# A change to a kernel

A Trainium2 kernel in raw Bass. Each change is traced through the code before it is run; then its result is given, and at the end why.

## The inputs

From the reference program:

~~~python
kernel_name = 'mk_conv_seq_d1_conv_nchw512_04e874'
_drawn_inputs = setup_inputs
def setup_inputs(seed: int = 0):
    np.random.seed(seed)
    _w = jnp.asarray
    def _rec_inputs():
        import jax
        import jax.numpy as jnp
        _gk = jax.random.key(seed)
        x = 7.22e-05 + 1 * jax.random.normal(jax.random.fold_in(_gk, 1), (16, 512, 32, 32), jnp.float32)
        return x
    x = _rec_inputs()
    def _L0_conv_setup():
        import jax, jax.numpy as jnp
        import numpy as np
        NUM_GROUPS = 32
        EPS = 1e-06
        def group_norm(x, gamma, beta):
            B, C, H, W = x.shape
            xg = x.reshape(B, NUM_GROUPS, C // NUM_GROUPS, H, W)
            mean = xg.mean(axis=(2, 3, 4), keepdims=True)
            var = xg.var(axis=(2, 3, 4), keepdims=True)
            xn = ((xg - mean) * jax.lax.rsqrt(var + EPS)).reshape(B, C, H, W)
            return xn * gamma[None, :, None, None] + beta[None, :, None, None]
        def conv1x1(x, w, b):
            return jnp.einsum('bchw,oc->bohw', x, w) + b[None, :, None, None]
        key = jax.random.key(seed)
        B, C, H, W = (16, 512, 32, 32)
        ks = jax.random.split(key, 12)
        s = 1.0 / np.sqrt(C)
        return {'x': jax.random.normal(ks[0], (B, C, H, W), dtype=jnp.float32), 'gn_gamma': jnp.ones((C,), dtype=jnp.float32), 'gn_beta': jnp.zeros((C,), dtype=jnp.float32), 'wq': jax.random.normal(ks[1], (C, C), dtype=jnp.float32) * s, 'bq': jnp.zeros((C,), dtype=jnp.float32), 'wk': jax.random.normal(ks[2], (C, C), dtype=jnp.float32) * s, 'bk': jnp.zeros((C,), dtype=jnp.float32), 'wv': jax.random.normal(ks[3], (C, C), dtype=jnp.float32) * s, 'bv': jnp.zeros((C,), dtype=jnp.float32), 'wp': jax.random.normal(ks[4], (C, C), dtype=jnp.float32) * s, 'bp': jnp.zeros((C,), dtype=jnp.float32)}
    _L0_conv_all = _L0_conv_setup()
    _L0_conv_in = {k: v for k, v in _L0_conv_all.items() if k in ('gn_gamma', 'gn_beta', 'wq', 'bq', 'wk', 'bk', 'wv', 'bv', 'wp', 'bp', )}
    del _L0_conv_all
    return {
        "x": x,
        "L0_conv_gn_gamma": _L0_conv_in["gn_gamma"],
        "L0_conv_gn_beta": _L0_conv_in["gn_beta"],
        "L0_conv_wq": _L0_conv_in["wq"],
        "L0_conv_bq": _L0_conv_in["bq"],
        "L0_conv_wk": _L0_conv_in["wk"],
        "L0_conv_bk": _L0_conv_in["bk"],
        "L0_conv_wv": _L0_conv_in["wv"],
        "L0_conv_bv": _L0_conv_in["bv"],
        "L0_conv_wp": _L0_conv_in["wp"],
        "L0_conv_bp": _L0_conv_in["bp"],
    }
def setup_inputs(seed=0):
    import zlib
    import numpy as np
    out = dict(_drawn_inputs(seed))
    spreads = {'L0_conv_gn_gamma': (1.0, 0.551),
     'L0_conv_gn_beta': (0.0, 0.1),
     'L0_conv_bq': (0.0, 0.8),
     'L0_conv_bk': (0.0, 0.8),
     'L0_conv_bv': (0.0, 0.1),
     'L0_conv_bp': (0.0, 0.1)}
    factors = {}
    for name, (base, spread) in spreads.items():
        noise = np.random.default_rng([zlib.crc32(name.encode()), seed]).standard_normal(out[name].shape)
        drawn = base * np.exp(spread * noise) if base else spread * noise
        out[name] = jnp.asarray(drawn.astype(out[name].dtype))
    for name, factor in factors.items():
        out[name] = (out[name] * factor).astype(out[name].dtype)
    return out
~~~

## The kernel

This version passes the check below. Parts that the changes do not touch are left out, as marked.

~~~python
from contextlib import ExitStack
import numpy as np
import concourse.bass as bass
from concourse import mybir
F32 = mybir.dt.float32
F32R = mybir.dt.float32r
ALU = mybir.AluOpType
ACT = mybir.ActivationFunctionType
AX = mybir.AxisListType
GAMMA, BETA, BQ, BK, BV, BP = range(6)
LEFT = {name: n for n, name in enumerate(("A11", "A12", "A22", "S1", "S2", "S3", "S4"))}
RAW = {made: n + 1 for n, made in enumerate((
    ("W11", 0), ("W22", 0), ("W11", 1), ("S3", 0), ("S1", 0), ("S2", 0), ("W21", 0), ("S4", 0),
    ("W22", 1), ("S3", 1), ("S1", 1), ("S2", 1), ("W21", 1), ("S4", 1)))}
SPLIT = {name: n + 1 for n, name in enumerate((
    ("A11", 0), ("A22", 0), ("A11", 1), ("S3", 0), ("S1", 0), ("S2", 0), ("A12", 0), ("S4", 0),
    ("A22", 1), ("S3", 1), ("S2", 1), ("S1", 1), ("A12", 1), ("S4", 1)))}
PLAIN = {name: n for n, name in enumerate(("A11", "A12", "A22"))}
SUMS = {name: n for n, name in enumerate(("S1", "S2", "S3", "S4"))}
RIGHT = {name: n for n, name in enumerate(("T1", "T3", "T2", "T4"))}
def build(nc, x, wq, wk, wv, wpt, vecs, scratch, out):
    B, C, N = x.shape
    P = 128
    KC = C // P
    KH = KC // 2
    NT = N // P
    HN = N // 2
    HT = NT // 2
    GROUP = C // 32
    EPS = 1e-6
    SCALE = float(C) ** -0.5
    BN_OUT = 6
    Q = 32
    NQ = P // Q
    PAIRS = NT // 2
    GW = HN // 2
    WARM_UP = 5
    STAT_STEPS = 12
    LOWEST = -3.0e38
    def tile_of(n):
        return n // 2 + HT * (n % 2)
    def at_start(b):
        return isinstance(b, int) and b == 0
    ctx = ExitStack()
    with ctx:
        def sb(name, shape, dt=F32):
            return ctx.enter_context(nc.sbuf_tensor(name, shape, dt))
        def sem(name):
            return ctx.enter_context(nc.semaphore(name))
# ... lines 50 to 57 left out
        with ExitStack() as early:
            w_q, w_k, w_v, w_pt = [early.enter_context(nc.sbuf_tensor(n, [P, KC, C], F32))
                                   for n in ("w_q", "w_k", "w_v", "w_pt")]
            bias_dot = early.enter_context(nc.sbuf_tensor("bias_dot", [P, 3, C], F32))
# ... lines 62 to 65 left out
        blocks_in = sb("blocks_in", [P, 2, N])
        blocks_out = sb("blocks_out", [P, N])
        res = sb("res", [P, 2, HN])
        s1_buf = sb("s1_buf", [P, HN])
# ... lines 70 to 103 left out
        ps = ctx.enter_context(nc.psum_tensor("ps", [P, 8, HN], F32))
# ... lines 105 to 132 left out
        s_v = sem("s_v")
        s_vfree = sem("s_vfree")
        s_o = sem("s_o")
        s_whi = sem("s_whi")
        s_xhi = sem("s_xhi")
# ... lines 138 to 142 left out
        s_vhi = sem("s_vhi")
# ... lines 144 to 165 left out
        s_ptlo = sem("s_ptlo")
        s_vlo = sem("s_vlo")
        s_res = sem("s_res")
        m_dram = nc.dram_tensor("m_parts", (2, P, KC, C), F32, kind="Internal").ap()
        sums_dram = nc.dram_tensor("sum_parts", (2, P, KC, C), F32, kind="Internal").ap()
        block = ctx.enter_context(nc.Block())
        def image_rows(ap, b, chunk):
            return ap[bass.ds(b, 1), chunk * P:(chunk + 1) * P, :].rearrange("a p i -> p (a i)")
        def group_rows(ap, b, chunk, grp):
            rows = ap[bass.ds(b, 1), chunk * P:(chunk + 1) * P, :].rearrange("a p (s n) -> p (a s) n", s=2)
            return rows[:, :, grp * GW:(grp + 1) * GW]
        def by_half(ap):
            return ap.rearrange("p (s n) -> p s n", s=2)
        def half_of(buf, n):
            return buf[:, n // 2, n % 2 * HN:(n % 2 + 1) * HN]
        def left_all(operand, name, kk):
            at = (LEFT[name] * KH + kk) * GW
            return operand[:, :, at:at + GW]
        def left_tile(operand, name, kk, p):
            at = (LEFT[name] * KH + kk) * GW + p % 2 * P
            return operand[:, p // 2, at:at + P]
        def first_all(operand, chunk, half):
            at = (KC * half + chunk) * GW
            return operand[:, :, at:at + GW]
        def first_tile(operand, chunk, n):
            at = (KC * (n % 2) + chunk) * GW + n // 2 % 2 * P
            return operand[:, n // 2 // 2, at:at + P]
        def first_banks(n):
            at = n // 2 % 2 * 4 + n % 2 * 2
            return ps[:, at:at + 2, :].rearrange("p a i -> p (a i)")
        def right(xs, tvs, name, kk):
            if name in RIGHT:
                return tvs[:, RIGHT[name] * KH + kk, :]
            k, half = int(name[1]) - 1, int(name[2]) - 1
            return xs[:, KH * k + kk, half * HN:(half + 1) * HN]
        def pt_tile(operand, n):
            at = (n // 2 % 2 + 2 * (n % 2)) * P
            keys = operand[:, n // HT, :].rearrange("p (t i) -> p t i", t=NT)[:, :, at:at + P]
            return keys.rearrange("p t (q a) -> p t q a", a=Q)
        def fetched(n):
            return blocks_in[:, n % 2, :].rearrange("p (q t a) -> p t q a", q=NQ, t=NT)
        def pt_keys(operand, grp, j):
            return operand[:, grp, j * HN:(j + 1) * HN]
        def raw_of(name, kk):
            if name == "W21":
                return res[:, kk, :]
            if name in ("W11", "W22"):
                n = ("W11", "W22").index(name)
                return blocks_out[:, n * HN:(n + 1) * HN] if kk else (s1_buf, s125_buf)[n][:]
            return half_of(blocks_in if kk else prob, ("S1", "S3", "S2", "S4").index(name))
        def g_raw(name):
            return {"A11": res[:, 0, :], "A12": res[:, 1, :], "A21": s1_buf[:], "A22": s125_buf[:],
                    "S1": s125_buf[:], "S3": s1_buf[:], "S2": res[:, 0, :], "S4": res[:, 1, :]}[name]
        def g_block(part, name):
            if name == "A21":
                return up_lo[:, 1, (6 + part) * HN:(7 + part) * HN]
            return (g_hi, g_lo)[part][:, PLAIN[name], :]
        def u_left(part, name, k, kk):
            at = k * GW + kk * P
            if name in SUMS:
                return (ms_hi, ms_lo)[part][:, SUMS[name], at:at + P]
            return g_block(part, name)[:, at:at + P]
        def res_b(g):
            return half_of(blocks_in, g)
        def key_half(k, half):
            return x_in[:, k, half * HN:(half + 1) * HN]
        def t_raw(name, kk):
            return key_half(*{"T1": (kk, 0), "T3": (kk, 1), "T2": (KH + kk, 1), "T4": (KH + kk, 0)}[name])
        def bank_of(p, name):
            return ps[:, p % 2 * 4 + ("E11", "E12", "E21", "E22").index(name), :]
        @block.sync
        def _(sp):
            def spill(b, n):
                sp.wait_ge(s_blocks, NT * b + n + 1)
                blocks = blocks_out[:].rearrange("p (r t a) -> p r t a", r=NQ, t=NT)
                for q in range(NQ):
                    sp.dma_start(scratch[tile_of(n), :, :, q, :].rearrange("r b e -> b r e"),
                                 blocks[q * Q:(q + 1) * Q, :, :, :].rearrange("b r t a -> b r (t a)")
                                 ).then_inc(s_spill, 16)
            def fetch(b, n):
                sp.wait_ge(s_spill, 16 * NQ * (NT * b + n + 1))
                if n >= 2:
                    sp.wait_ge(s_ptlo, NT * b + n - 1)
                sp.dma_start(blocks_in[:, n % 2, :],
                             scratch[tile_of(n)].rearrange("r b q e -> (r b) (q e)")).then_inc(s_fetch, 16)
            def load_a(b, g):
                if g < 2:
                    sp.wait_ge(s_e21, PAIRS * b + PAIRS)
                else:
                    sp.wait_ge(s_out_a[g % 2], 16 * (2 * b + 1))
                sp.dma_start(by_half(res[:, g % 2, :]), group_rows(x, b, g, 0)).then_inc(s_res_a[g % 2], 16)
            def store_a(b, g):
                sp.wait_ge(s_res, 2 * KC * b + g + 1)
                sp.dma_start(group_rows(out, b, g, 0), by_half(res[:, g % 2, :])).then_inc(s_out_a[g % 2], 16)
            def load_b(b, g):
                if g == 0:
                    sp.wait_ge(s_ptlo, NT * b + NT)
                sp.dma_start(by_half(res_b(g)), group_rows(x, b, g, 1)).then_inc(s_res_b[g], 16)
            def store_b(b, g):
                sp.wait_ge(s_res, 2 * KC * b + KC + g + 1)
                sp.dma_start(group_rows(out, b, g, 1), by_half(res_b(g))).then_inc(s_out_b, 16)
            def body(b, has_next):
                if has_next:
                    sp.wait_ge(s_tlo, 8 * b + 8)
                    if at_start(b):
# ... lines 271 to 281 left out
                for n in range(NT):
# ... lines 283 to 286 left out
                    fetch(b, n)
                if has_next:
                    sp.wait_ge(s_v, NT * b + NT)
                    if at_start(b):
# ... lines 291 to 322 left out
            def root(b):
                pool.wait_ge(s_stat, STAT_STEPS * b + STAT_STEPS)
                nc.gpsimd.tensor_tensor(var_eps[:], var[:, 0:KC], eps[:], ALU.add).then_inc(s_var_eps, 1)
                pool.wait_ge(s_var_eps, b + 1)
                nc.gpsimd.tensor_tensor(rstd[:], var_eps[:], half_neg[:], ALU.pow).then_inc(s_rstd, 1)
# ... lines 328 to 338 left out
        def _(pe):
            def three(acc, left_hi, left_lo, right_hi, right_lo, start, stop, adds=False):
                nc.tensor.matmul(acc, left_hi, right_hi, start=start, stop=False, skip_group_check=adds)
                nc.tensor.matmul(acc, left_hi, right_lo, start=False, stop=False, skip_group_check=adds)
                return nc.tensor.matmul(acc, left_lo, right_hi, start=False, stop=stop, skip_group_check=adds)
            def u_product(b, kk, number, bank, left, rhs, start):
                for k in range(KH):
                    last = three(ps[:, 4 * kk + bank, :], u_left(0, left, k, kk), u_left(1, left, k, kk),
                                 right(x_hi, tv_hi, rhs, k), right(x_lo, tv_lo, rhs, k),
                                 start and k == 0, k == KH - 1, adds=not start)
                last.then_inc(s_up[number], 1)
            def results_out(b, bank):
                pe.wait_ge(s_res, 2 * KC * b - 2 * KC + bank + 1)
            def u1(b, kk):
                if kk == 0:
                    pe.wait_ge(s_xlo, KC * b + KC)
                results_out(b, 4 * kk + 1)
                u_product(b, kk, 1, 1, "A11", "B11", True)
            def u2(b, kk):
                u_product(b, kk, 2, 0, "A12", "B21", True)
            def u6(b, kk):
                if kk == 0:
                    pe.wait_ge(s_sload, 32 * b)
                    pe.wait_ge(s_tlo, 8 * b + KH * RIGHT["T2"] + KH)
                pe.wait_ge(s_a1, KH * b - KH + kk + 1)
                u_product(b, kk, 6, 1, "S2", "T2", False)
            def u7(b, kk):
                results_out(b, 4 * kk + 2)
                u_product(b, kk, 7, 2, "S3", "T3", True)
            def u5(b, kk):
                pe.wait_ge(s_a12, KH * b - KH + kk + 1)
                u_product(b, kk, 5, 1, "S1", "T1", False)
            def u3(b, kk):
                pe.wait_ge(s_a125, KH * b - KH + kk + 1)
                u_product(b, kk, 3, 1, "S4", "B22", False)
            def u4(b, kk):
                if kk == 0:
                    pe.wait_ge(s_tlo, 8 * b + 8)
                pe.wait_ge(s_raw, 14 * b + RAW["W22", kk])
                u_product(b, kk, 4, 2, "A22", "T4", False)
            def score_half(b, p, kk, number, acc, left, rhs, start):
                if p == 0:
                    pe.wait_ge(s_ulo, 14 * b + SPLIT[left, kk])
                last = three(acc, left_tile(up_hi, left, kk, p), left_tile(up_lo, left, kk, p),
                             right(x_hi, tv_hi, rhs, kk), right(x_lo, tv_lo, rhs, kk),
                             start and kk == 0, kk == KH - 1, adds=not start)
                if kk == KH - 1:
                    last.then_inc(s_prod[number], 1)
            def score_product(b, p, number, acc, left, rhs, start):
                for kk in range(KH):
                    score_half(b, p, kk, number, acc, left, rhs, start)
            def w_read(b, p, made):
                if p < 2:
                    pe.wait_ge(s_raw, 14 * b + RAW[made, p])
            def p1(b, p):
                w_read(b, p, "S1")
                if p >= 2:
                    pe.wait_ge(s_exp, NT * b + 2 * p - 3)
                score_product(b, p, 1, bank_of(p, "E12"), "A11", "B11", True)
            def p2_half(b, p, kk):
                if kk == 0:
                    w_read(b, p, "W11")
                score_half(b, p, kk, 2, bank_of(p, "E11"), "A12", "B21", True)
            def p2(b, p):
                for kk in range(KH):
                    p2_half(b, p, kk)
            def p7_half(b, p, kk):
                if kk == 0:
                    w_read(b, p, "W21")
                    if p >= 2:
                        pe.wait_ge(s_exp, NT * b + 2 * p - 2)
                score_half(b, p, kk, 7, bank_of(p, "E21"), "S3", "T3", True)
            def p7(b, p):
                for kk in range(KH):
                    p7_half(b, p, kk)
            def p6(b, p):
                pe.wait_ge(s_s1, PAIRS * b + p + 1)
                score_product(b, p, 6, bank_of(p, "E12"), "S2", "T2", False)
            def p5(b, p):
                pe.wait_ge(s_s12, PAIRS * b + p + 1)
                score_product(b, p, 5, bank_of(p, "E12"), "S1", "T1", False)
            def p3(b, p):
                pe.wait_ge(s_s125, PAIRS * b + p + 1)
                score_product(b, p, 3, bank_of(p, "E12"), "S4", "B22", False)
            def p4(b, p):
                pe.wait_ge(s_e22, PAIRS * b + p + 1)
                score_product(b, p, 4, bank_of(p, "E21"), "A22", "T4", False)
            def v_turn(b, j):
                pe.wait_ge(s_exp, NT * b + HT + j // 2 + 1)
                if j == 0 and not at_start(b):
                    pe.wait_ge(s_mload, 32 * b)
                pix = slice(j * P, (j + 1) * P)
                for k in range(KC):
                    last = three(ps[:, j, :], x_hi[:, k, pix], x_lo[:, k, pix], ms_hi[:, k, :], ms_lo[:, k, :],
                                 k == 0, k == KC - 1)
                last.then_inc(s_v, 1)
            def o_step(grp, g, j):
                cols = slice(g * P, (g + 1) * P)
                return three(ps[:, KC * grp + g, :], tv_hi[:, j, cols], tv_lo[:, j, cols], pt_keys(up_hi, grp, j),
                             pt_keys(up_lo, grp, j), j == 0, j == NT - 1)
            def o_by_chunk(b, grp):
                pe.wait_ge(s_ptlo, NT * b + HT * grp + HT)
                steps = [(g, j) for g in range(KC) for j in range(NT)]
                steps.remove((0, NT - 1))
                steps.insert(2 * (NT - 1), (0, NT - 1))
                for g, j in steps:
                    if grp == 0 and g == 0:
                        pe.wait_ge(s_vlo, NT * b + j + 1)
                    last = o_step(grp, g, j)
                    if j == NT - 1:
                        last.then_inc(s_o, 1)
            def o_by_key(b, grp):
                pe.wait_ge(s_ptlo, NT * b + HT * grp + HT)
                for j in range(NT):
                    for g in range(KC):
                        last = o_step(grp, g, j)
                        if j == NT - 1:
                            last.then_inc(s_o, 1)
                    if j < NT - 1:
                        last.then_inc(s_vfree, 1)
            def first_u(half, chunk):
                if half == 1:
                    pe.wait_ge(s_wlo, KC + chunk + 1)
                pix = slice(half * HN, (half + 1) * HN)
                for k in range(KC):
                    if half == 0 and chunk == 0:
                        pe.wait_ge(s_xlo, k + 1)
                    block = f"A{chunk // KH + 1}{k // KH + 1}"
                    last = three(ps[:, KC * half + chunk, :], u_left(0, block, k % KH, chunk % KH),
                                 u_left(1, block, k % KH, chunk % KH), x_hi[:, k, pix], x_lo[:, k, pix],
                                 k == 0, k == KC - 1)
                last.then_inc(s_u0, 1)
            def first_scores(n):
                if n < 4:
                    pe.wait_ge(s_u0lo, KC * (n % 2) + KC)
                else:
                    pe.wait_ge(s_exp, n - 3)
                for half in range(2):
                    keys = slice(half * HN, (half + 1) * HN)
                    for c in range(KC):
                        last = three(ps[:, n // 2 % 2 * 4 + n % 2 * 2 + half, :], first_tile(up_hi, c, n),
                                     first_tile(up_lo, c, n), x_hi[:, c, keys], x_lo[:, c, keys], c == 0, c == KC - 1)
                last.then_inc(s_e0, 1)
            def first():
                for half in range(2):
                    for chunk in range(KC):
                        first_u(half, chunk)
                for n in range(NT):
                    first_scores(n)
                for j in range(NT):
                    v_turn(0, j)
                o_by_chunk(0, 0)
                o_by_key(0, 1)
                for n in s_prod:
                    pe.sem_inc(s_prod[n], PAIRS)
            def body(b, has_next):
                u1(b, 0)
                u2(b, 0)
                u6(b, 0)
                u7(b, 0)
                u5(b, 0)
                u1(b, 1)
                u2(b, 1)
                u3(b, 0)
                u6(b, 1)
                u4(b, 0)
                u7(b, 1)
                u5(b, 1)
                p1(b, 0)
                u3(b, 1)
                u4(b, 1)
                p7_half(b, 0, 0)
                p2_half(b, 0, 0)
                p7_half(b, 0, 1)
                p6(b, 0)
                p1(b, 1)
                p2_half(b, 0, 1)
                p5(b, 0)
                for p in range(1, PAIRS):
                    if p >= 2:
                        p1(b, p)
                    p2(b, p)
                    p3(b, p - 1)
                    p6(b, p)
                    p4(b, p - 1)
                    p7(b, p)
                    p5(b, p)
                v_turn(b, 0)
                p3(b, PAIRS - 1)
                v_turn(b, 1)
                p4(b, PAIRS - 1)
                for j in range(2, NT):
                    v_turn(b, j)
                o_by_chunk(b, 0)
                if has_next:
                    o_by_key(b, 1)
                else:
                    o_by_chunk(b, 1)
            pe.wait_ge(s_const, 1)
            for _ in range(WARM_UP):
                nc.tensor.matmul(ps[:, 7, 0:2 * P], prob[:, 0, 0:P], prob[:, 0, 0:2 * P], start=True, stop=True)
            for k in range(KC):
                pe.wait_ge(s_wq[k], 16)
                pe.wait_ge(s_wk[k], 16)
                for g in range(KC):
                    last = nc.tensor.matmul(ps[:, g, :], w_q[:, k, g * P:(g + 1) * P], w_k[:, k, :],
                                            start=(k == 0), stop=(k == KC - 1))
                    if k == KC - 1:
                        last.then_inc(s_g, 1)
            pe.wait_ge(s_wv, 16)
            pe.wait_ge(s_wpt, 16)
            for g in range(KC):
                for k in range(KC):
                    last = nc.tensor.matmul(ps[:, 4 + g, :], w_v[:, k, g * P:(g + 1) * P], w_pt[:, k, :],
                                            start=(k == 0), stop=(k == KC - 1))
                last.then_inc(s_m, 1)
            pe.wait_ge(s_wlo, KC)
            first()
            with nc.tensor.Fori(1, B - 1) as b:
                body(b, True)
            body(B - 1, False)
        @block.scalar
        def _(act):
            def w_copy(b, kk, product, made, bank, name, half):
                act.wait_ge(s_up[product], KH * b - KH + kk + 1)
                if name == "W21":
                    act.wait_ge(s_out_a[kk], 16 * 2 * b)
                nc.scalar.activation(raw_of(name, kk), ps[:, 4 * kk + bank, :], ACT.Identity,
                                     bias=u_bias[:, kk + KH * half:kk + KH * half + 1]).then_inc(made, 1)
            def split_left(b, name, kk):
                src = {"A11": "W11", "A12": "W21", "A22": "W22"}.get(name, name)
                act.wait_ge(s_raw, 14 * b + RAW[src, kk])
                nc.scalar.activation(left_all(up_hi, name, kk), by_half(raw_of(src, kk)), ACT.Copy).then_inc(s_uhi, 1)
            def u_stage(b):
                w_copy(b, 0, 1, s_a1, 1, "W11", 0)
                split_left(b, "A11", 0)
                w_copy(b, 0, 6, s_a12, 1, "W21", 1)
                w_copy(b, 0, 5, s_a125, 1, "W22", 1)
                split_left(b, "A22", 0)
                w_copy(b, 1, 1, s_a1, 1, "W11", 0)
                split_left(b, "A11", 1)
                split_left(b, "S3", 0)
                w_copy(b, 1, 6, s_a12, 1, "W21", 1)
                split_left(b, "S1", 0)
                split_left(b, "S2", 0)
                split_left(b, "A12", 0)
                w_copy(b, 1, 5, s_a125, 1, "W22", 1)
                split_left(b, "S4", 0)
                split_left(b, "A22", 1)
                copy_s1(b, 0)
                split_left(b, "S3", 1)
                split_left(b, "S2", 1)
                split_left(b, "S1", 1)
                split_left(b, "A12", 1)
                split_left(b, "S4", 1)
            def copy_s1(b, p):
                act.wait_ge(s_prod[1], PAIRS * b + p + 1)
                if p == 0:
                    act.wait_ge(s_ulo, 14 * b + SPLIT["S3", 0])
                act.wait_ge(s_e11, PAIRS * b + p)
                nc.scalar.activation(s1_buf[:], bank_of(p, "E12"), ACT.Copy).then_inc(s_s1, 1)
            def copy_s12(b, p):
                act.wait_ge(s_prod[6], PAIRS * b + p + 1)
                if p >= 2:
                    act.wait_ge(s_e21, PAIRS * b + p - 1)
                else:
                    act.wait_ge(s_ulo, 14 * b + SPLIT["S4", p])
                nc.scalar.activation(res[:, p % 2, :], bank_of(p, "E12"), ACT.Copy).then_inc(s_s12, 1)
            def copy_s125(b, p):
                act.wait_ge(s_prod[5], PAIRS * b + p + 1)
                act.wait_ge(s_e22, PAIRS * b + p)
                nc.scalar.activation(s125_buf[:], bank_of(p, "E12"), ACT.Copy).then_inc(s_s125, 1)
            def exponent(b, n):
                act.wait_ge(s_shift, NT * b + n + 1)
                if n >= 2:
                    act.wait_ge(s_blocks, NT * b + n - 1)
                at = n // 2 % 2 * 4 + n % 2 * 2
                nc.scalar.activation(prob[:, n % 2, :], ps[:, at:at + 2, :].rearrange("p a i -> p (a i)"), ACT.Exp,
                                     bias=neg_shift[:, n % 2:n % 2 + 1],
                                     accum_out=row_sum[:, n % 2:n % 2 + 1]).then_inc(s_exp, 1)
            def split_pt(b, n):
                act.wait_ge(s_fetch, 16 * (NT * b + n + 1))
                if at_start(b):
                    act.wait_ge(s_e0, HT * (n // HT) + HT)
                else:
                    act.wait_ge(s_prod[4], PAIRS * b + 2 * (n // HT) + 2)
                nc.scalar.activation(pt_tile(up_hi, n), fetched(n), ACT.Copy).then_inc(s_pthi, 1)
            def split_v(b, j):
                act.wait_ge(s_v, NT * b + j + 1)
                if at_start(b) and j == 0:
                    act.wait_ge(s_sstore, 32)
                nc.scalar.activation(tv_hi[:, j, :], ps[:, j, :], ACT.Copy).then_inc(s_vhi, 1)
            def split_x(b, k):
                act.wait_ge(s_y, KC * b + k + 1)
                nc.scalar.activation(x_hi[:, k, :], x_in[:, k, :], ACT.Identity,
                                     bias=vec[:, BETA, k:k + 1]).then_inc(s_xhi, 1)
            def split_t(b, name, kk):
                n = RIGHT[name] * KH + kk
                act.wait_ge(s_traw, 8 * b + n + 1)
                if n < NT - 1:
                    act.wait_ge(s_vfree, (NT - 1) * b - (NT - 1) + n + 1)
                else:
                    act.wait_ge(s_o, 2 * KC * b)
                nc.scalar.activation(tv_hi[:, n, :], t_raw(name, kk), ACT.Copy).then_inc(s_thi, 1)
            def next_image(b):
                for k in range(KC):
                    split_x(b, k)
                for name in RIGHT:
                    for kk in range(KH):
                        split_t(b, name, kk)
            def first():
# ... lines 650 to 680 left out
                next_image(1)
            def body(b, has_next):
                u_stage(b)
                copy_s12(b, 0)
# ... lines 685 to 709 left out
                split_pt(b, 7)
                if has_next:
                    next_image(b + 1)
            for k in range(KC):
# ... lines 714 to 725 left out
            for k in range(KC):
                split_x(0, k)
            for g in range(KC):
                act.wait_ge(s_m, g + 1)
# ... lines 730 to 741 left out
        def _(dve):
            def moments(b, k):
                dve.wait_ge(s_x[k], 16 * (b + 1))
                for n in range(2):
                    last = nc.vector.bn_stats(bn[:, k, n * BN_OUT:(n + 1) * BN_OUT], key_half(k, n))
                last.then_inc(s_bn, 1)
            def group_mean(s, src, dst):
                dve.wait_ge(s_stat, s)
                nc.vector.transpose(stat_t[:], src[:]).then_inc(s_stat, 1)
                dve.wait_ge(s_stat, s + 1)
                nc.vector.tensor_reduce(stat_g[:], stat_t[:].rearrange("p (h r) -> p h r", r=GROUP), AX.X,
                                        ALU.add).then_inc(s_stat, 1)
                dve.wait_ge(s_stat, s + 2)
                nc.vector.tensor_scalar(stat_w[:].rearrange("p (h r) -> p h r", r=GROUP),
                                        stat_g[:].unsqueeze(2).to_broadcast([P, 2, GROUP]), 1.0 / GROUP, None,
                                        ALU.mult).then_inc(s_stat, 1)
                dve.wait_ge(s_stat, s + 3)
                nc.vector.transpose(dst[:], stat_w[:]).then_inc(s_stat, 1)
            means = stat[:, 0:2 * KC].rearrange("p (k s) -> p k s", s=2)
            group_means = mean[:, 0:2 * KC].rearrange("p (k s) -> p k s", s=2)[:, :, 0]
            def group_stats(b):
# ... lines 763 to 765 left out
                for k in range(KC):
                    last = nc.vector.bn_aggr(means[:, k, :], bn[:, k, :])
                last.then_inc(s_stat, 1)
                group_mean(s + 1, stat, mean)
                dve.wait_ge(s_stat, s + 5)
# ... lines 771 to 776 left out
            def centre(b):
                dve.wait_ge(s_rstd, b + 1)
                nc.vector.tensor_tensor(gain[:], rstd[:], vec[:, GAMMA, :], ALU.mult).then_inc(s_gain, 1)
                dve.wait_ge(s_gain, b + 1)
                for k in range(KC):
                    nc.vector.tensor_scalar(x_in[:, k, :], x_in[:, k, :], mean[:, 2 * k:2 * k + 1], gain[:, k:k + 1],
                                            ALU.subtract, ALU.mult).then_inc(s_y, 1)
            def split_x(b, k):
                dve.wait_ge(s_xhi, KC * b + k + 1)
                nc.vector.scalar_tensor_tensor(out=x_lo[:, k, :], in0=x_in[:, k, :], scalar=vec[:, BETA, k:k + 1],
                                               in1=x_hi[:, k, :].bitcast(F32), op0=ALU.add,
                                               op1=ALU.subtract).then_inc(s_xlo, 1)
            def raw_t(b, kk, name):
                dst = t_raw(name, kk)
                t1, t2 = t_raw("T1", kk), t_raw("T2", kk)
                beta = vec[:, BETA, KH + kk:KH + kk + 1]
                if name == "T1":
                    nc.vector.tensor_tensor(dst, key_half(kk, 1), key_half(kk, 0), ALU.subtract).then_inc(s_traw, 1)
                    return
                dve.wait_ge(s_traw, 8 * b + {"T3": 1, "T2": 3, "T4": 5}[name] + kk)
                src, scalar, other = {"T3": (key_half(KH + kk, 1), beta_step[:, kk:kk + 1], key_half(kk, 1)),
                                      "T2": (key_half(KH + kk, 1), beta, t1),
                                      "T4": (key_half(KH + kk, 0), beta, t2)}[name]
                nc.vector.scalar_tensor_tensor(out=dst, in0=src, scalar=scalar, in1=other, op0=ALU.add,
                                               op1=ALU.subtract).then_inc(s_traw, 1)
            def split_t(b, name, kk):
                n = RIGHT[name] * KH + kk
                dve.wait_ge(s_thi, 8 * b + n + 1)
                nc.vector.tensor_tensor(tv_lo[:, n, :], t_raw(name, kk), tv_hi[:, n, :].bitcast(F32),
                                        ALU.subtract).then_inc(s_tlo, 1)
            def column_sums(n, src, width, dst):
                nc.vector.tensor_reduce(dot_q[:, 0:width], src.rearrange("p (c r) -> p c r", r=Q), AX.X, ALU.add,
                                        apply_transpose=True).then_inc(s_dotq, 1)
                dve.wait_ge(s_dotq, n + 1)
                for q in range(NQ):
                    last = nc.vector.tensor_copy(dot_4[0:Q, q, 0:width], dot_q[q * Q:(q + 1) * Q, 0:width])
                last.then_inc(s_dot4, 1)
                dve.wait_ge(s_dot4, n + 1)
                nc.vector.tensor_reduce(dot_s[0:Q, 0:width], dot_4[0:Q, :, 0:width].rearrange("p q c -> p c q"), AX.X,
                                        ALU.add).then_inc(s_dots, 1)
                dve.wait_ge(s_dots, n + 1)
                for a in range(NQ):
                    last = nc.vector.tensor_copy(dst[a * Q:(a + 1) * Q, :], dot_s[0:Q, 0:width].rearrange(
                        "p (m a) -> p m a", a=NQ)[:, :, a])
                last.then_inc(s_dot, 1)
            def split_left(b, name, kk):
                src = {"A11": "W11", "A12": "W21", "A22": "W22"}.get(name, name)
                dve.wait_ge(s_uhi, 14 * b + SPLIT[name, kk])
                nc.vector.tensor_tensor(left_all(up_lo, name, kk), by_half(raw_of(src, kk)),
                                        left_all(up_hi, name, kk).bitcast(F32), ALU.subtract).then_inc(s_ulo, 1)
            def w_block(b, name, kk, product, copied, bank):
                dve.wait_ge(s_up[product], KH * b - KH + kk + 1)
                dve.wait_ge(copied, KH * b - KH + kk + 1)
                nc.vector.tensor_tensor(raw_of(name, kk), ps[:, 4 * kk + bank, :], raw_of(name, kk),
                                        ALU.add).then_inc(s_raw, 1)
            def w11(b, kk):
                w_block(b, "W11", kk, 2, s_a1, 0)
            def w22(b, kk):
                w_block(b, "W22", kk, 7, s_a125, 2)
            def w21(b, kk):
                w_block(b, "W21", kk, 4, s_a12, 2)
            def sum3(b, kk):
                dve.wait_ge(s_up[3], KH * b - KH + kk + 1)
                dve.wait_ge(s_raw, 14 * b + RAW["W11", kk])
                if kk == 1:
                    dve.wait_ge(s_out_b, 16 * KC * b)
                nc.vector.scalar_tensor_tensor(out=raw_of("S3", kk), in0=ps[:, 4 * kk + 1, :],
                                               scalar=u_bias[:, kk:kk + 1], in1=raw_of("W11", kk), op0=ALU.add,
                                               op1=ALU.subtract, reverse1=True).then_inc(s_raw, 1)
            def sum1(b, kk):
                dve.wait_ge(s_raw, 14 * b + RAW["W22", kk])
                nc.vector.scalar_tensor_tensor(out=raw_of("S1", kk), in0=ps[:, 4 * kk + 1, :],
                                               scalar=u_bias[:, kk:kk + 1], in1=raw_of("W22", kk), op0=ALU.add,
                                               op1=ALU.add).then_inc(s_raw, 1)
            def sum2(b, kk):
                dve.wait_ge(s_raw, 14 * b + RAW["S1", kk])
                nc.vector.tensor_tensor(raw_of("S2", kk), raw_of("S1", kk), raw_of("W11", kk),
                                        ALU.subtract).then_inc(s_raw, 1)
            def sum4(b, kk):
                dve.wait_ge(s_raw, 14 * b + RAW["W21", kk])
                nc.vector.tensor_tensor(raw_of("S4", kk), raw_of("W21", kk), raw_of("S2", kk),
                                        ALU.subtract).then_inc(s_raw, 1)
# ... lines 859 to 887 left out
            def g_sums():
                for n, (name, a, c, op) in enumerate((("S1", "A22", "A21", ALU.add), ("S3", "A11", "A21", ALU.subtract),
                                                      ("S2", "S1", "A11", ALU.subtract),
                                                      ("S4", "A12", "S2", ALU.subtract))):
                    if n == 0:
                        dve.wait_ge(s_wlo, KC)
                    else:
                        dve.wait_ge(s_gsum, n)
                    nc.vector.tensor_tensor(g_raw(name), g_raw(a), g_raw(c), op).then_inc(s_gsum, 1)
            def split_g_sums():
                for n, name in enumerate(("S1", "S3", "S2", "S4")):
                    dve.wait_ge(s_gshi, n + 1)
                    nc.vector.tensor_tensor(tv_lo[:, SUMS[name], :], g_raw(name), tv_hi[:, SUMS[name], :].bitcast(F32),
                                            ALU.subtract).then_inc(s_gslo, 1)
            def e11(b, p):
                dve.wait_ge(s_prod[2], PAIRS * b + p + 1)
                dve.wait_ge(s_s1, PAIRS * b + p + 1)
                dve.sem_inc(s_met, 1)
                nc.vector.tensor_tensor_reduce(out=bank_of(p, "E11"), in0=bank_of(p, "E11"), in1=s1_buf[:], scale=1.0,
                                               scalar=LOWEST, op0=ALU.add, op1=ALU.max,
                                               accum_out=max_part[:, p % 2:p % 2 + 1]).then_inc(s_e11, 1)
            def e22(b, p):
                dve.wait_ge(s_prod[7], PAIRS * b + p + 1)
                dve.wait_ge(s_s125, PAIRS * b + p + 1)
                dve.sem_inc(s_met, 1)
                nc.vector.tensor_tensor_reduce(out=bank_of(p, "E22"), in0=bank_of(p, "E21"), in1=s125_buf[:],
                                               scale=1.0, scalar=LOWEST, op0=ALU.add, op1=ALU.max,
                                               accum_out=max_part[:, 3:4]).then_inc(s_e22, 1)
            def e12(b, p):
                dve.wait_ge(s_prod[3], PAIRS * b + p + 1)
                nc.vector.tensor_reduce(max_part[:, 2:3], bank_of(p, "E12"), AX.X, ALU.max).then_inc(s_max12, 1)
                dve.wait_ge(s_max12, PAIRS * b + p + 1)
                nc.vector.tensor_tensor(row_max[:, 0:1], max_part[:, p % 2:p % 2 + 1], max_part[:, 2:3],
                                        ALU.max).then_inc(s_rmax, 1)
                dve.wait_ge(s_rmax, PAIRS * b + p + 1)
                shift(2 * p)
            def e21(b, p):
                dve.wait_ge(s_prod[4], PAIRS * b + p + 1)
                dve.sem_inc(s_met, 1)
                nc.vector.tensor_tensor_reduce(out=bank_of(p, "E21"), in0=bank_of(p, "E21"), in1=res[:, p % 2, :],
                                               scale=1.0, scalar=max_part[:, 3:4], op0=ALU.add, op1=ALU.max,
                                               accum_out=row_max[:, 1:2]).then_inc(s_e21, 1)
                dve.wait_ge(s_e21, PAIRS * b + p + 1)
                shift(2 * p + 1)
            def shift(n):
                t, at = tile_of(n), n % 2
                nc.vector.scalar_tensor_tensor(out=neg_shift[:, at:at + 1], in0=row_max[:, at:at + 1],
                                               scalar=t_bias[:, t:t + 1], in1=t_bias[:, t:t + 1], op0=ALU.add,
                                               op1=ALU.subtract, reverse1=True).then_inc(s_shift, 1)
            def inverse(b, n):
                dve.wait_ge(s_exp, NT * b + n + 1)
                nc.vector.reciprocal(row_inv[:, n % 2:n % 2 + 1], row_sum[:, n % 2:n % 2 + 1]).then_inc(s_inv, 1)
                dve.wait_ge(s_inv, NT * b + n + 1)
                nc.vector.tensor_scalar(prob[:, n % 2, :], prob[:, n % 2, :], row_inv[:, n % 2:n % 2 + 1], None,
                                        ALU.mult).then_inc(s_scaled, 1)
            def transpose_blocks(b, n):
                if not (at_start(b) and n == 0):
                    dve.wait_ge(s_spill, 16 * NQ * (NT * b + n))
                dve.wait_ge(s_scaled, NT * b + n + 1)
                nc.vector.transpose(blocks_out[:].rearrange("p (q t a) -> p t q a", q=NQ, t=NT),
                                    prob[:, n % 2, :].rearrange("p (t q a) -> p t q a", q=NQ, a=Q)
                                    ).then_inc(s_blocks, 1)
            def split_pt(b, n):
                dve.wait_ge(s_pthi, NT * b + n + 1)
                nc.vector.tensor_tensor(pt_tile(up_lo, n), fetched(n), pt_tile(up_hi, n).bitcast(F32),
                                        ALU.subtract).then_inc(s_ptlo, 1)
            def split_v(b, j):
                dve.wait_ge(s_vhi, NT * b + j + 1)
                nc.vector.tensor_tensor(tv_lo[:, j, :], ps[:, j, :], tv_hi[:, j, :].bitcast(F32),
                                        ALU.subtract).then_inc(s_vlo, 1)
            def result(b, grp, g):
                dve.wait_ge(s_o, 2 * KC * b + KC * grp + g + 1)
                if grp == 0:
                    dve.wait_ge(s_res_a[g % 2], 16 * (2 * b + g // 2 + 1))
                    rows = res[:, g % 2, :]
                else:
                    dve.wait_ge(s_res_b[g], 16 * (b + 1))
                    rows = res_b(g)
                acc = ps[:, KC * grp + g, :]
                nc.vector.scalar_tensor_tensor(out=rows, in0=acc, scalar=o_bias[:, g:g + 1], in1=rows, op0=ALU.add,
                                               op1=ALU.add).then_inc(s_res, 1)
            def bias_product(which, weight, arrived, column, k, before):
                dve.wait_ge(arrived, 16)
                if k == 0:
                    nc.vector.tensor_scalar(bias_dot[:, which, :], weight[:, 0, :], vec[:, column, 0:1], None,
                                            ALU.mult).then_inc(s_bdot, 1)
                else:
                    dve.wait_ge(s_bdot, before)
                    nc.vector.scalar_tensor_tensor(out=bias_dot[:, which, :], in0=weight[:, k, :],
                                                   scalar=vec[:, column, k:k + 1], in1=bias_dot[:, which, :],
                                                   op0=ALU.mult, op1=ALU.add).then_inc(s_bdot, 1)
            def add_kdot(b, k, dst):
                if k == 0:
                    nc.vector.tensor_scalar(dst, x_in[:, 0, :], k_row[:, 0:1], k_const[:],
                                            ALU.mult, ALU.add).then_inc(s_kdot, 1)
                else:
                    dve.wait_ge(s_kdot, KC * b + k)
                    nc.vector.scalar_tensor_tensor(out=dst, in0=x_in[:, k, :], scalar=k_row[:, k:k + 1], in1=dst,
                                                   op0=ALU.mult, op1=ALU.add).then_inc(s_kdot, 1)
            def image_sums(b, kdot):
                dve.wait_ge(s_kdot, KC * b + KC)
                column_sums(b + 1, kdot, N // Q, t_bias)
            def finish(b, has_next):
                result(b, 0, 0)
                if has_next:
                    centre(b + 1)
                result(b, 0, 1)
                if has_next:
                    for k in range(KC):
                        split_x(b + 1, k)
                result(b, 0, 2)
                if has_next:
                    for k in range(KC):
                        add_kdot(b + 1, k, blocks_out[:])
                result(b, 0, 3)
                if has_next:
                    image_sums(b + 1, blocks_out[:])
                    for name in RIGHT:
                        for kk in range(KH):
                            raw_t(b + 1, kk, name)
                    for name in ("T1", "T3", "T2"):
                        for kk in range(KH):
                            split_t(b + 1, name, kk)
                result(b, 1, 0)
                result(b, 1, 1)
                if has_next:
                    for kk in range(KH):
                        split_t(b + 1, "T4", kk)
                result(b, 1, 2)
                result(b, 1, 3)
            def first_u(half, chunk):
                turn = KC * half + chunk
                dve.wait_ge(s_u0hi, turn + 1)
                nc.vector.scalar_tensor_tensor(out=first_all(up_lo, chunk, half), in0=by_half(ps[:, turn, :]),
                                               scalar=u_bias[:, chunk:chunk + 1],
                                               in1=first_all(up_hi, chunk, half).bitcast(F32), op0=ALU.add,
                                               op1=ALU.subtract).then_inc(s_u0lo, 1)
            def first_max(n):
                dve.wait_ge(s_e0, n + 1)
                nc.vector.tensor_reduce(row_max[:, n % 2:n % 2 + 1], first_banks(n), AX.X, ALU.max).then_inc(s_max0, 1)
                dve.wait_ge(s_max0, n + 1)
                shift(n)
            def first():
                dve.wait_ge(s_bias, 8)
                for k in range(KC):
                    add_kdot(0, k, x_in[:, 0, :])
                for chunk in range(KC):
                    first_u(0, chunk)
                image_sums(0, x_in[:, 0, :])
                for chunk in range(KC):
                    first_u(1, chunk)
                for n in range(NT):
                    first_max(n)
                    if n == 0:
                        g_sums()
                    if n >= 1:
                        transpose_blocks(0, n - 1)
                    if n == 1:
                        split_g_sums()
                    if n == 4:
                        split_pt(0, 0)
                    if n == 5:
                        split_pt(0, 1)
                        split_pt(0, 2)
                    if n == 6:
                        split_pt(0, 3)
                    inverse(0, n)
                split_v(0, 0)
                transpose_blocks(0, 7)
                split_v(0, 1)
                split_pt(0, 4)
                split_v(0, 2)
                moments(1, 0)
                split_v(0, 3)
                split_pt(0, 5)
                moments(1, 1)
                split_v(0, 4)
                split_v(0, 5)
                split_pt(0, 6)
                split_v(0, 6)
                split_v(0, 7)
                split_pt(0, 7)
                moments(1, 2)
                moments(1, 3)
                group_stats(1)
                finish(0, True)
            def body(b, has_next):
                u_stage(b)
                e11(b, 0)
                for p in range(1, PAIRS):
                    e22(b, p - 1)
                    e11(b, p)
                    if p >= 2:
                        transpose_blocks(b, 2 * p - 3)
                    e12(b, p - 1)
                    if p >= 3:
                        split_pt(b, 2 * p - 5)
                    e21(b, p - 1)
                    inverse(b, 2 * p - 2)
                    transpose_blocks(b, 2 * p - 2)
                    if p >= 2:
                        split_pt(b, 2 * p - 4)
                    inverse(b, 2 * p - 1)
                e22(b, PAIRS - 1)
                transpose_blocks(b, 5)
                split_v(b, 0)
                e12(b, PAIRS - 1)
                split_pt(b, 3)
                split_v(b, 1)
                e21(b, PAIRS - 1)
                inverse(b, 6)
                transpose_blocks(b, 6)
                split_pt(b, 4)
                inverse(b, 7)
                split_v(b, 2)
                transpose_blocks(b, 7)
                split_v(b, 3)
                split_v(b, 4)
                split_v(b, 5)
                split_pt(b, 5)
                split_v(b, 6)
                split_v(b, 7)
                if has_next:
                    for k in range(KC):
                        moments(b + 1, k)
                split_pt(b, 6)
                split_pt(b, 7)
                if has_next:
                    group_stats(b + 1)
                finish(b, has_next)
            def lower_g(n, name):
                dve.wait_ge(s_whi, n + 1)
                nc.vector.tensor_tensor(g_block(1, name), g_raw(name), g_block(0, name).bitcast(F32),
                                        ALU.subtract).then_inc(s_wlo, 1)
            def lower_m(g):
                dve.wait_ge(s_whi, KC + g + 1)
                nc.vector.tensor_tensor(ms_lo[:, g, :], ps[:, 4 + g, :], ms_hi[:, g, :].bitcast(F32),
                                        ALU.subtract).then_inc(s_wlo, 1)
# ... lines 1126 to 1138 left out
            for k in range(KC):
                split_x(0, k)
            for k in range(KC):
                bias_product(2, w_pt, s_wpt, BV, k, 2 * KC + k)
# ... lines 1143 to 1171 left out
def kernel(**inputs):
# ... lines 1173 to 1187 left out
    args = [nc.dram_tensor(n, a.shape, mybir.dt.from_np(a.dtype), kind="ExternalInput").ap() for n, a in arrays.items()]
    out = nc.dram_tensor("out", (b, c, h * w), F32, kind="ExternalOutput").ap()
    scratch = nc.dram_tensor("scratch", (h * w // 128, 4, 32, 4, h * w // 4), F32, kind="Internal").ap()
    build(nc, *args, scratch, out)
    result = run_bass_kernel_spmd(nc, [arrays], core_ids=[0])
    return result.results[0]["out"].reshape(b, c, h, w)
~~~

## The check

Each version is built for the chip and then run in the instruction-level simulator with its race detector on. The run must end, and the outputs must be finite and agree with the reference within bounds. A version can fail by a data race, a semaphore race, a deadlock, NaN or inf, wrong values, a read of memory that it has not written, or a refusal by the build. The simulator fills memory that was never written with NaN and refuses most reads of bytes that still belong to an earlier tile.

## Change 1, to the kernel above

~~~diff
--- before.py
+++ after.py
@@ -438,23 +438,20 @@
                              pt_keys(up_lo, grp, j), j == 0, j == NT - 1)
             def o_by_chunk(b, grp):
                 pe.wait_ge(s_ptlo, NT * b + HT * grp + HT)
-                steps = [(g, j) for g in range(KC) for j in range(NT)]
-                steps.remove((0, NT - 1))
-                steps.insert(2 * (NT - 1), (0, NT - 1))
-                for g, j in steps:
-                    if grp == 0 and g == 0:
-                        pe.wait_ge(s_vlo, NT * b + j + 1)
-                    last = o_step(grp, g, j)
-                    if j == NT - 1:
-                        last.then_inc(s_o, 1)
+                for g in range(KC):
+                    for j in range(NT):
+                        last = o_step(grp, g, j)
+                    last.then_inc(s_o, 1)
             def o_by_key(b, grp):
                 pe.wait_ge(s_ptlo, NT * b + HT * grp + HT)
                 for j in range(NT):
+                    if grp == 0:
+                        pe.wait_ge(s_vlo, NT * b + j + 1)
                     for g in range(KC):
                         last = o_step(grp, g, j)
                         if j == NT - 1:
                             last.then_inc(s_o, 1)
-                    if j < NT - 1:
+                    if grp == 1 and j < NT - 1:
                         last.then_inc(s_vfree, 1)
             def first_u(half, chunk):
                 if half == 1:
@@ -487,7 +484,7 @@
                     first_scores(n)
                 for j in range(NT):
                     v_turn(0, j)
-                o_by_chunk(0, 0)
+                o_by_key(0, 0)
                 o_by_key(0, 1)
                 for n in s_prod:
                     pe.sem_inc(s_prod[n], PAIRS)
@@ -529,7 +526,7 @@
                 p4(b, PAIRS - 1)
                 for j in range(2, NT):
                     v_turn(b, j)
-                o_by_chunk(b, 0)
+                o_by_key(b, 0)
                 if has_next:
                     o_by_key(b, 1)
                 else:
@@ -988,23 +985,22 @@
                 dve.wait_ge(s_kdot, KC * b + KC)
                 column_sums(b + 1, kdot, N // Q, t_bias)
             def finish(b, has_next):
-                result(b, 0, 0)
                 if has_next:
                     centre(b + 1)
+                    for k in range(KC):
+                        split_x(b + 1, k)
+                    for k in range(KC):
+                        add_kdot(b + 1, k, blocks_out[:])
+                    image_sums(b + 1, blocks_out[:])
+                result(b, 0, 0)
                 result(b, 0, 1)
                 if has_next:
-                    for k in range(KC):
-                        split_x(b + 1, k)
-                result(b, 0, 2)
-                if has_next:
-                    for k in range(KC):
-                        add_kdot(b + 1, k, blocks_out[:])
-                result(b, 0, 3)
-                if has_next:
-                    image_sums(b + 1, blocks_out[:])
                     for name in RIGHT:
                         for kk in range(KH):
                             raw_t(b + 1, kk, name)
+                result(b, 0, 2)
+                result(b, 0, 3)
+                if has_next:
                     for name in ("T1", "T3", "T2"):
                         for kk in range(KH):
                             split_t(b + 1, name, kk)
~~~

### Trace

1. Hunks in order.
 - `o_by_chunk`: loses its reordered steps and its `s_vlo` waits. It touches banks `KC * grp + g` and `s_o`.
 - `o_by_key`: gains `s_vlo >= NT * b + j + 1` for grp 0. `s_vfree` now increments only for grp 1.
 - `first` and `body` on PE: group 0 now calls `o_by_key`, so banks 0 to 3 are filled with j outermost.
 - `finish` on DVE: `centre`, `split_x`, `add_kdot` and `image_sums` move ahead of `result(b, 0, 0)`. `raw_t` moves ahead of `result(b, 0, 2)`. This touches x_in, x_lo, blocks_out and t_bias.

2. Counts on `s_o`. With grp 0 and j = 7, g = 0..3 each increment once. Group 1 adds four more, in either form. `result` waits for `2 * KC * b + KC * grp + g + 1`, which is 8b+1..8b+4 and then 8b+5..8b+8. The total per image stays 8 and the g order is kept, so the counts agree.

3. Counts on `s_vfree`. The guard `grp == 1 and j < NT - 1` gives 7 per image that has a next one. ACT `split_t(b+1, ...)` waits for `(NT - 1) * (b+1) - (NT - 1) + n + 1` = 7b+n+1. For b = 0, n = 0 that is 1, met by group 1 at j = 0, and for n = 6 it is 7. Group 0 has finished reading `tv_hi[:, j]` by then, because PE matmuls complete in program order. This closes.

4. Does `o_by_chunk(b, 1)` on the last image still need `s_vlo`? It comes after `o_by_key(b, 0)`, whose j = 7 trip waited for `s_vlo >= 8b+8`. All eight V tiles are then split and banks 4 to 7 have been read. This closes.

5. Who else uses banks 0 to 3 when group 0 begins? `v_turn(b, j)` writes `ps[:, j, :]`, so V tile j sits in bank j. ACT `split_v` reads it into `tv_hi`, and DVE `split_v` reads it again:
 `nc.vector.tensor_tensor(tv_lo[:, j, :], ps[:, j, :], tv_hi[:, j, :].bitcast(F32), ALU.subtract).then_inc(s_vlo, 1)`.
 Bank j is therefore free only at `s_vlo >= 8b+j+1`.

6. The old order, for comparison. The list had (0,0)..(0,6), then (1,0)..(1,6), then (0,7). Before bank 1 was first written at (1,0), the step (0,6) had waited for `s_vlo >= 8b+7`, so banks 1, 2 and 3 had been read. Bank 0 was first written after `s_vlo >= 8b+1`, exactly its own split.

7. The new order at image 0, j = 0. PE waits for `s_ptlo >= 4` and `s_vlo >= 1`. It then issues `o_step(0, 0, 0)` into bank 0, `o_step(0, 1, 0)` into bank 1, and likewise banks 2 and 3, each with start set by `j == 0`. At `s_vlo == 1` only V tile 0 has been split. Could another wait order banks 1 to 3?

8. DVE `first` is printed. `split_pt(0, 3)` comes at n == 6, so `s_ptlo` reaches 4 before the first `split_v`. After the loop come `split_v(0, 0)`, `transpose_blocks(0, 7)`, `split_v(0, 1)`, `split_pt(0, 4)`, `split_v(0, 2)`, `moments(1, 0)`, `split_v(0, 3)`. So `s_ptlo >= 4` says nothing about tile 1, and `s_vlo >= 1` is met by `split_v(0, 0)` alone.

9. PE also passes `v_turn(0, 0..7)`, which wait for `s_exp` up to 8. `exponent(0, 7)` depends on `shift(7)`, which precedes `split_v(0, 0)` on DVE. That gives no edge from `split_v(0, 1)` either. The DVE instructions between the two splits include `transpose_blocks(0, 7)`, which waits for `s_spill >= 16 * NQ * 7`. The read of bank 1 therefore comes well after the increment that releases PE.

10. Does the j = 1 wait help? `pe.wait_ge(s_vlo, NT * b + 2)` stands after all four j = 0 steps, so it is too late for banks 1 to 3. The PE write of bank 1 and the DVE read of bank 1 in `split_v(0, 1)` have no ordering edge. The write may destroy V tile 1 before its low part is formed. The Trainium skill's page "PSUM — Partial Sum Buffer" says that a TensorE write and a VectorE access to one bank and quadrant must be guarded by a semaphore and that the chip does not arbitrate them. The layout of ACT `first` is left out, but a later ACT read could only add another unordered pair.

11. The same place at a middle image, b = 5. DVE runs `split_v(b, 1)` before `e21(b, PAIRS - 1)`, and `v_turn` 6 and 7 need `s_exp >= 48`, which follows from that e21's shift. So bank 1 is ordered in `body`. But `split_v(b, 2)` follows `inverse(b, 7)`, which waits for that same `s_exp` value, and `split_v(b, 3)` is later still. Banks 2 and 3 stay unordered with `o_step(0, 2, 0)` and `o_step(0, 3, 0)`. The last image has the same pattern.

12. Moved DVE work: is x_hi or x_lo overwritten early? `centre(b+1)` no longer follows `s_o`. By then DVE `split_v(b, 7)` has passed, through `s_vhi` and `s_v`, and the `s_v` of j = 7 is on the last reading matmul of image b. This closes.

13. Does blocks_out get overwritten while it is being spilled? `split_pt(b, 7)` precedes `finish`. It waits for `s_pthi`, which follows `s_fetch` for n = 7, and that fetch waits for `s_spill` up to `16 * NQ * (NT * b + 8)`. `add_kdot` is therefore safe.

14. Do the x_in users around `raw_t` keep their order? `split_x` on DVE has waited for all `s_xhi` of the image, so ACT has read x_in. `add_kdot` is followed by `image_sums`, which waits for `s_kdot`, so its reads finish before `raw_t` rewrites x_in. `centre` waits for `s_rstd`, which comes from GpSimd after the statistics and depends on no `result`, so no cycle appears.

15. Weighing. The counts match and nothing waits for ever, and the moved DVE work is ordered. The fault is in `o_by_key(b, 0)`. Its j = 0 trip overwrites banks 1 to 3 with only tile 0's split awaited. It is met first in image 0, on bank 1, against `split_v(0, 1)`, and it is missing on every schedule. Wrong values could follow, but the race detector should meet the unordered PSUM accesses first. The forecast is a data race.

Verdict before the run: it fails with a data race (chance of passing: 3 in 100).

### Result

The version failed with a data race.

~~~text
PsumBankConflict: PSUM bank conflict (core 0): PE WRITE(ps) and the earlier Activation READ(ps) both use PSUM bank 1, partitions 0-31, and nothing orders them: the earlier instruction is Activation instruction #50 and engine PE is only synchronized with Activation instructions through #49.
Prior Instruction I-2594 : ACT Activation wait:S[s_v]>=2 out=[dt.float32r@tv_hi_set+512:[[4096, 128], [1, 512]]] in=[dt.float32@ps_set+512:[[4096, 128], [1, 512]], 0, 1, 0] func=ActivationFunctionType.Copy  update:S[s_vhi]++1
Current Instruction I-967 :  PE Matmult out=[dt.float32@ps_set+512:[[4096, 128], [1, 512]]] in=[dt.float32r@up_hi_set:[[8192, 128], [1, 512]], dt.float32r@tv_hi_set+128:[[4096, 128], [1, 128]]] start_tensor_calc=True stop_tensor_calc=False tile_size=(128, 128) tile_position=(0, 0) 
~~~

## Trying a fix

Step 10 found this fault. PE's I-967 is the first write of bank 1; I-2594, Activation #50 with `s_v>=2`, is ACT's `split_v(0, 1)`, sharing the missing edge with the DVE read. Before j = 0, `s_vlo` must reach `NT * b + KC`, freeing all four banks.

~~~diff
--- before.py
+++ after.py
@@ -447,5 +447,5 @@
                 for j in range(NT):
                     if grp == 0:
-                        pe.wait_ge(s_vlo, NT * b + j + 1)
+                        pe.wait_ge(s_vlo, NT * b + max(j + 1, KC))
                     for g in range(KC):
                         last = o_step(grp, g, j)
~~~

At `s_vlo >= 8b+4` DVE has read banks 0 to 3, and each DVE split waited for ACT's through `s_vhi`, so both reads precede the writes in every image. The j = 7 wait still reaches 8b+8 before banks 4 to 7 are rewritten. The four splits need only earlier `v_turn` work and spills, so no cycle appears. Some risk remains in the moved DVE work, which touches left-out lines. Chance of passing: 90 in 100.

The patched version passed the check.

The run confirms that the wait closes the reported pair and that no deadlock appears; the patched version was not run on a chip. It cures the fault. Trip j = 0 gives up starting before tiles 1 to 3 are split; `max(j + 1, KC)` keeps the key-outer order. Two wordings need correcting: "the first write of bank 1" is group 0's first, after `v_turn(0, 1)`; "need only" omits work ahead on DVE, such as `moments(1, 0)`. That no cycle appears also rests on ACT's order in `first` and in part of `body`, whose lines are left out; there the passing run is the only support.

## Why change 1 failed

The rule that decides the case is that a write into a PSUM bank must be ordered behind every earlier read by another engine of that bank in the quadrants it writes, not only behind the split that forms the operand it consumes. It comes from the Trainium skill's page "PSUM — Partial Sum Buffer": the chip does not arbitrate, an overlap raises `PSUM_COLLISION`, and the colliding reader mostly gets wrong data.

The removed `steps` list gave that order, since the wait at (0, 6) stood ahead of (1, 0).

A chip would be exposed (not run). Even without an overlap, an early write destroys V before it is split.

The trace in hindsight. The forecast was right, by the real cause. Steps 7 to 10 decided it.

Step 10 followed DVE's read in `split_v(0, 1)`, and step 15 expected the unordered accesses to be met first there; the message names ACT's read of the same bank, which step 5 had listed. Step 10 left the ACT order in `first` open, and the message settles it for bank 1.

The pairs on banks 2 and 3 in step 11 are not shown by the message; the patched version orders them as well. Its pass supports steps 12 to 14 in the simulator only.

To carry over. When a matmul loop is reordered so that its first trip opens several PSUM banks, check that the waits ahead of that trip, taken together, cover every earlier reader on another engine of every bank it opens, and not only the operand the trip consumes.
